# A change to a kernel

A Trainium2 kernel in raw Bass. Each change is traced through the code before it is run; then its result is given, and at the end why.

## The inputs

The reference program's inputs, by name, type and shape:

~~~text
x: float32 [128, 128, 256]
ctx_1024: float32 [128, 128, 256]
mask_1x1xSxS2_ik0: int32 [1, 1, 128, 128]
g_xattn: float32 [1]
g_ffn: float32 [1]
L0_xattn_Wv: float32 [256, 256]
L0_xattn_bv: float32 [256]
L0_xattn_Wk: float32 [256, 256]
L0_xattn_bk: float32 [256]
L0_xattn_Wq: float32 [256, 256]
L0_xattn_bq: float32 [256]
L0_xattn_Wo: float32 [256, 256]
L0_xattn_bo: float32 [256]
L0_ffn_weight: float32 [256, 256]
L0_ffn_aux_weight1: float32 [256, 256]
L0_ffn_aux_weight2: float32 [256, 256]
L0_ffn_bias: float32 [256]
~~~

## The kernel

This version passes the check below. Parts that the changes do not touch are left out, as marked.

~~~python
from contextlib import ExitStack
import concourse.bass as bass
from concourse import mybir
F32 = mybir.dt.float32
F32R = mybir.dt.float32r
BF16 = mybir.dt.bfloat16
I32 = mybir.dt.int32
ACT = mybir.ActivationFunctionType
ALU = mybir.AluOpType
AX = mybir.AxisListType
P = 128
E = 256
KT = E // P
H = 16
D = E // H
G = 4
ROWS = 2 * D
SLOTS = H // G
PAIR = 2
TOK = PAIR * P
X_RING = 8
Y_RING = 4
V_RING = 3
EPS = 1e-5
FAR = 2.0 ** 100
def gated_xattn_block(nc, x, ctx, mask, g_xattn, g_ffn, Wv, bv, Wk, bk, Wq, bq, Wo, bo,
                      W1, W2, W3, b_ffn, out):
    NP = x.shape[0] // PAIR
    NB = NP * PAIR
    END = NP - 6
    x_v = x.rearrange("(p b) s e -> s p b e", b=PAIR)
    ctx_v = ctx.rearrange("(p b) s e -> s p b e", b=PAIR)
    out_v = out.rearrange("(p b) s e -> s p b e", b=PAIR)
    with ExitStack() as stack:
        def sb(name, shape, dt=F32):
            return stack.enter_context(nc.sbuf_tensor(name, shape, dt))
        def psum(name, shape):
            return stack.enter_context(nc.psum_tensor(name, shape, F32))
        def sem(name):
            return stack.enter_context(nc.semaphore(name))
        ident = sb("ident", [P, P])
# ... lines 42 to 49 left out
        parity, one_row = sb("parity", [P, 2]), sb("one_row", [P, KT, 2])
# ... lines 51 to 59 left out
        ctx_T = sb("ctx_T", [P, KT, TOK])
        xn, yn = sb("xn", [P, PAIR, E]), sb("yn", [P, PAIR, E])
        xT, cT, yT, aT = (sb(n, [P, 2, KT, TOK], F32R) for n in ("xT", "cT", "yT", "aT"))
        q_aug = [sb(f"q_aug{i}", [P, PAIR, SLOTS, P]) for i in range(2)]
        k_aug = [sb(f"k_aug{i}", [P, PAIR, SLOTS, P]) for i in range(2)]
        v_ones = [sb(f"v_ones{i}", [P, PAIR, H, 2 * D]) for i in range(V_RING)]
        neg_max = [sb(f"neg_max{i}", [P, D + P]) for i in range(2)]
        probs = [sb(f"probs{i}", [P, G, SLOTS, P]) for i in range(2)]
        a_den = [sb(f"a_den{i}", [P, 2, KT, PAIR, P]) for i in range(2)]
        a_rows, den_wide, a_norm = (sb(n, [P, KT * TOK]) for n in ("a_rows", "den_wide", "a_norm"))
        den, den_r = sb("den", [P, 32]), sb("den_r", [P, 32])
        y = [sb(f"y{i}", [P, PAIR, E]) for i in range(Y_RING)]
        th = sb("th", [P, PAIR, E])
        stat6 = sb("stat6", [P, 3, PAIR, 6])
        stat2 = [sb(f"stat2{i}", [P, 2, PAIR, 2]) for i in range(2)]
        ln_t = sb("ln_t", [P, 5, 2 * PAIR])
        ln_v = sb("ln_v", [P, 5, PAIR])
        wT_s, w23_s, w123_s, wo_g = y[1], y[2], y[3], yn
        scratch_a = nc.dram_tensor("scratch_a", [2, P, KT * TOK], F32, kind="Internal").ap()
        scratch_r = nc.dram_tensor("scratch_r", [2 * G, KT * TOK], F32, kind="Internal").ap()
        ps_s = psum("ps_s", [P, G, SLOTS, P])
        ps_x = psum("ps_x", [P, SLOTS, P])
        ps_m = [psum(f"ps_m{i}", [P, 512]) for i in range(3)]
        BANK = {"cT": 1, "xT": 0, "k": 0, "q": 1, "v": 1, "yT": 2, "o": 2, "f": 2}
        def bank(name, p):
            if p == 0 and name == "xT":
                return ps_m[2]
            if p == 0 and name == "v":
                return ps_x[:].rearrange("p s q -> p (s q)")
            if p >= NP - 3 and name == "o" or p == NP - 1 and name == "yT":
                return ps_m[1]
            if p >= NP - 5 and name == "yT" or p == NP - 1 and name == "f":
                return ps_m[0]
            return ps_m[BANK[name]]
# ... lines 94 to 101 left out
        consts_ready, zeros_ready, ones_ready, spreads_ready, scales_ready, biases_ready = (sem(n) for n in (
            "consts_ready", "zeros_ready", "ones_ready", "spreads_ready", "scales_ready", "biases_ready"))
        w_high, wk_ready, wq_ready, wv_ready, far_ready, far_turned, farT_ready = (sem(n) for n in (
            "w_high", "wk_ready", "wq_ready", "wv_ready", "far_ready", "far_turned", "farT_ready"))
# ... lines 106 to 110 left out
         stat2_ready, recip_ready, a_norm_ready, aT_high, aT_ready, x_biased) = (sem(n) for n in (
             "ctx_turned", "cT_high", "cT_ready", "xT_done", "xT_high", "xT_ready", "yT_done", "yT_high", "yT_ready", "k_done",
             "k_ready", "q_done", "q_ready", "v_done", "v_ready", "o_done", "y_ready", "f_done", "f_kept", "f_biased", "th_ready",
             "th_gated", "res_ready", "stat1_ready", "stat2_ready", "recip_ready", "a_norm_ready", "aT_high", "aT_ready",
             "x_biased"))
        xn_ready, yn_ready = sem("xn_ready"), sem("yn_ready")
        (s_done, max_ready, max_turned, q_ready2, t_done, t_masked, probs_ready, pv_done, a_ready) = (sem(n) for n in (
            "s_done", "max_ready", "max_turned", "q_ready2", "t_done", "t_masked", "probs_ready", "pv_done", "a_ready"))
        ln_step, ln_v_step, x_step, y_step = sem("ln_step"), sem("ln_v_step"), sem("x_step"), sem("y_step")
        IDENT = 2
        RSTD = 8
        block = stack.enter_context(nc.Block())
        def wait(eng, semaphore, value):
            if value > 0:
                eng.wait_ge(semaphore, value)
        def is_pair(p):
            return 0 <= p < NP
        def is_batch(i):
            return 0 <= i < NB
        def yn_of(p):
            return ctx_in[0] if p == NP - 1 else yn
        def yT_of(p):
            return xT if p == NP - 1 else yT
        def th_of(p):
            return xn if p == NP - 1 else th
        def flat(a):
            return a.rearrange("p a b -> p (a b)")
        def heads_of(slot):
            return [(j, (slot // 2) * 2 * G + 2 * j + slot % 2) for j in range(G)]
        @block.sync
        def _(sp):
            def load_weight(dst, src, landed):
                sp.dma_start(dst[:], src.rearrange("(k p) n -> p k n", p=P)).then_inc(landed, 16)
            def load_column(dst, src, landed):
                sp.dma_start(dst[:], src.rearrange("(k p) -> p k", p=P), allow_slow_non_contiguous=True).then_inc(landed, 16)
            def load_x(p):
                wait(sp, y_ready, p - X_RING + 1)
                sp.dma_start(x_in[p % X_RING][:], x_v[:, p]).then_inc(x_landed[p % X_RING], 16)
            def load_ctx(p):
                wait(sp, ctx_turned, p - 1)
                if p == 0:
                    sp.dma_start(ctx_in[0][:], ctx_v[:, 0]).then_inc(ctx_landed[0], 16)
                    return
                for a in range(G):
                    rows = slice(a * 32, (a + 1) * 32)
                    sp.dma_start(ctx_in[p % 2][rows].rearrange("c n (b e) -> c (n b) e", e=64),
                                 ctx[PAIR * p:PAIR * (p + 1), :, a * 64:(a + 1) * 64].rearrange("n (b c) e -> c (n b) e", c=32)
                                 ).then_inc(ctx_landed[p % 2], 16)
            def load_first():
# ... lines 160 to 167 left out
                for r in range(G):
                    sp.dma_start(mask_4[r * ROWS:(r + 1) * ROWS], mask[0, 0].rearrange("(c i) k -> i c k", i=ROWS)).then_inc(mask_landed, 16)
                load_ctx(1)
                load_x(2)
                for j, src in enumerate((g_xattn, g_ffn)):
                    sp.dma_start(gates[:, j:j + 1], src.rearrange("(a n) -> a n", a=1).to_broadcast([P, 1])).then_inc(gates_landed, 16)
            def wo_rows(src, m):
                return src.rearrange("(m j a d) n -> m a j d n", m=KT, a=2, d=D)[m]
            def load_later():
                for dst, src in ((w2_s, W2), (w3_s, W3), (w1_s, W1)):
                    load_weight(dst, src, ffn_landed)
                for m in range(KT):
                    for a in range(2):
                        sp.dma_start(wo_raw[a * 64:(a + 1) * 64, m, :], wo_rows(Wo, m)[a]).then_inc(out_landed, 16)
                        sp.dma_start(bv_c[a * 64:(a + 1) * 64, m:m + 1],
                                     bv.rearrange("(m j a d) -> m a j d", m=KT, a=2, d=D)[m, a].unsqueeze(2),
                                     allow_slow_non_contiguous=True).then_inc(out_landed, 16)
                sp.dma_start(bo_raw[:], bo.rearrange("(a n) -> a n", a=1)).then_inc(out_landed, 16)
                sp.dma_start(bf_wide[:], b_ffn.rearrange("(a n) -> a n", a=1).to_broadcast([P, E])).then_inc(bf_landed, 16)
                load_ctx(2)
                load_x(3)
            def write_reciprocals(p):
                sp.wait_ge(recip_ready, p + 1)
                wait(sp, wide_landed, 16 * p)
                sp.dma_start(scratch_r, den_r[:]).then_inc(r_landed, 16)
            def read_wide(p):
                sp.wait_ge(r_landed, 16 * (p + 1))
                wait(sp, a_norm_ready, p)
                sp.dma_start(den_wide[:], scratch_r.unsqueeze(1).to_broadcast([2 * G, D, KT * TOK])).then_inc(wide_landed, 16)
            def write_a(p):
                sp.wait_ge(a_ready, 2 * p + 2)
                wait(sp, a_landed, 16 * p)
                sp.dma_start(scratch_a.rearrange("a r c -> r a c"),
                             a_den[p % 2][:].rearrange("p a m n q -> p a (m n q)")).then_inc(sa_landed, 16)
            def read_den(p):
                sp.wait_ge(a_ready, 2 * p + 2)
                wait(sp, recip_ready, p)
                for a in range(2):
                    sp.dma_start(den[a * 64:(a + 1) * 64], a_den[p % 2][D::ROWS, a].rearrange("j m n q -> j (m n q)")).then_inc(den_landed, 16)
            def read_a(p):
                sp.wait_ge(sa_landed, 16 * (p + 1))
                wait(sp, a_norm_ready, p)
                rows = scratch_a.rearrange("a (j r) c -> (a j) r c", j=G)
                sp.dma_start(a_rows[:], rows[:, 0:D, :]).then_inc(a_landed, 16)
            def store(p):
                sp.wait_ge(res_ready, p + 1)
                sp.dma_start(out_v[:, p], y[p % Y_RING][:]).then_inc(y_stored[p % Y_RING], 16)
            load_first()
            load_later()
            for t in range(NP):
                if is_pair(t - 7):
                    store(t - 7)
                if is_pair(t + 3):
                    load_ctx(t + 3)
                if is_pair(t - 2):
                    read_den(t - 2)
                    write_a(t - 2)
                if is_pair(t + 4):
                    load_x(t + 4)
                if is_pair(t - 2):
                    write_reciprocals(t - 2)
                    read_a(t - 2)
                    read_wide(t - 2)
            y3, y2, y1, last = NP - 4, NP - 3, NP - 2, NP - 1
            store(NP - 7)
            read_den(y1)
            write_a(y1)
            write_reciprocals(y1)
            read_a(y1)
# ... lines 237 to 251 left out
        def _(pool):
            for tile, value in ((c_eps, EPS), (c_minus_half, -0.5)):
                nc.gpsimd.memset(tile[:], value)
            nc.gpsimd.memset(ident[:], 0.0).then_inc(consts_ready, 1)
            pool.wait_ge(consts_ready, 1)
            nc.gpsimd.affine_select(out=ident[:], in_=ident[:], compare_op=ALU.not_equal, fill=1.0, base=0,
                                    pattern=[[-1, P]], channel_multiplier=1).then_inc(consts_ready, 1)
            def rstd(run):
                vp, r, a, b, nm = (ln_t[:, j, :] for j in range(5))
                moments = stat2[run % 2][:].rearrange("p a b z -> p (a b) z")
                mean, var = moments[:, :, 0], moments[:, :, 1]
                nc.gpsimd.tensor_tensor(vp, var, c_eps[:], ALU.add).then_inc(ln_step, 1)
                pool.wait_ge(ln_step, RSTD * run + 1)
                nc.gpsimd.tensor_tensor(r, vp, c_minus_half[:], ALU.pow).then_inc(ln_step, 1)
                pool.wait_ge(ln_step, RSTD * run + 2)
                nc.gpsimd.tensor_tensor(a, r, r, ALU.mult).then_inc(ln_step, 1)
                pool.wait_ge(ln_step, RSTD * run + 3)
                nc.gpsimd.tensor_tensor(b, a, vp, ALU.mult).then_inc(ln_step, 1)
                pool.wait_ge(ln_step, RSTD * run + 4)
                nc.gpsimd.tensor_scalar(a, b, -0.5, 1.5, ALU.mult, ALU.add).then_inc(ln_step, 1)
                pool.wait_ge(ln_step, RSTD * run + 5)
                nc.gpsimd.tensor_tensor(r, r, a, ALU.mult).then_inc(ln_step, 1)
                pool.wait_ge(ln_step, RSTD * run + 6)
                nc.gpsimd.tensor_tensor(a, mean, r, ALU.mult).then_inc(ln_step, 1)
                pool.wait_ge(ln_step, RSTD * run + 7)
                nc.gpsimd.tensor_scalar(nm, a, -1.0, None, ALU.mult).then_inc(ln_step, 1)
                pool.wait_ge(ln_step, RSTD * run + 8)
            def normalise(which, dst, src, ready):
                for i in range(PAIR):
                    j = which * PAIR + i
                    nc.gpsimd.tensor_scalar(dst[:, i, :], src[:, i, :], ln_t[:, 1, j:j + 1], ln_t[:, 4, j:j + 1],
                                            ALU.mult, ALU.add).then_inc(ready, 1)
            def normalise_x(p):
                wait(pool, xT_done, p)
                pool.wait_ge(x_landed[p % X_RING], 16 * (p // X_RING + 1))
                normalise(0, xn, x_in[p % X_RING], xn_ready)
            def normalise_y(p):
                wait(pool, yT_done, p)
                pool.wait_ge(y_ready, p + 1)
                normalise(1, yn, y[p % Y_RING], yn_ready)
            def add_out_bias(p):
                if p == 0:
                    pool.wait_ge(bo_ready, 1)
                pool.wait_ge(xn_ready, PAIR * (p + 1))
                tile = x_in[p % X_RING][:]
                nc.gpsimd.tensor_tensor(tile, tile, bo_wide[:].unsqueeze(1).to_broadcast([P, PAIR, E]), ALU.add).then_inc(x_biased, 1)
            def low_of_ctx(p):
                pool.wait_ge(cT_high, p + 1)
                nc.gpsimd.tensor_tensor(flat(cT[:, 1]), flat(ctx_T[:]), flat(cT[:, 0]), ALU.subtract).then_inc(cT_ready, 1)
            def divide_a(p):
                pool.wait_ge(a_landed, 16 * (p + 1))
                pool.wait_ge(wide_landed, 16 * (p + 1))
                wait(pool, aT_ready, p)
                nc.gpsimd.tensor_tensor(a_norm[:], a_rows[:], den_wide[:], ALU.mult).then_inc(a_norm_ready, 1)
            def low_of_a(p):
                pool.wait_ge(aT_high, p + 1)
                wait(pool, o_done, p)
                nc.gpsimd.tensor_tensor(flat(aT[:, 1]), a_norm[:], flat(aT[:, 0]), ALU.subtract).then_inc(aT_ready, 1)
            def add_ffn_bias(p):
                if p == 0:
                    pool.wait_ge(bf_landed, 16)
                pool.wait_ge(f_kept, p + 1)
                nc.gpsimd.tensor_tensor(th[:], th[:], bf_wide[:].unsqueeze(1).to_broadcast([P, PAIR, E]), ALU.add).then_inc(f_biased, 1)
            def finish(p):
                pool.wait_ge(th_gated, p + 1)
                tile = flat(y[p % Y_RING][:])
                nc.gpsimd.tensor_tensor(tile, tile, flat(th[:]), ALU.add).then_inc(res_ready, 1)
            for i in range(2):
                nc.gpsimd.memset(neg_max[i][:], 0.0).then_inc(zeros_ready, 1)
            pool.wait_ge(stat1_ready, 1)
            rstd(0)
            normalise_x(0)
            nc.gpsimd.memset(ones_row[:], 1.0).then_inc(ones_ready, 1)
            nc.gpsimd.memset(v_ones[0][:].rearrange("p a b c -> p (a b c)"), 1.0).then_inc(ones_ready, 1)
            pool.wait_ge(stat1_ready, 2)
            rstd(1)
            normalise_x(1)
            for i in range(1, V_RING):
                nc.gpsimd.memset(v_ones[i][:].rearrange("p a b c -> p (a b c)"), 1.0).then_inc(ones_ready, 1)
            for t in range(NP):
                if t > 0 and is_pair(t + 1):
# ... lines 333 to 358 left out
            pool.wait_ge(ln_v_step, 1)
            nc.gpsimd.tensor_tensor(ln_v[:, 1, :], ln_v[:, 0, :], c_minus_half[:, 0:PAIR], ALU.pow).then_inc(ln_v_step, 1)
        @block.tensor
        def _(pe):
            PARTS = ((0, 0), (0, 1), (1, 0))
            TERMS = [(k, a, b) for k in range(KT) for a, b in PARTS]
            def transposes(dst, src):
                for k in range(KT):
                    for b in range(PAIR):
                        last = nc.tensor.transpose(dst[:, k * TOK + b * P:k * TOK + (b + 1) * P], src[:, b, k * P:(k + 1) * P], ident[:])
                return last
            def project_T(dst, w, src):
                for m in range(KT):
                    for n, (k, a, b) in enumerate(TERMS):
                        last = nc.tensor.matmul(dst[:, m * TOK:(m + 1) * TOK], w[:, a, k, m * P:(m + 1) * P], src[:, b, k, :],
                                                start=(n == 0), stop=(n == len(TERMS) - 1))
                return last
            def project(dst, src, w):
                for i in range(PAIR):
                    for n, (k, a, b) in enumerate(TERMS):
                        last = nc.tensor.matmul(dst[:, i * E:(i + 1) * E], src[:, a, k, i * P:(i + 1) * P], w[:, b, k, :],
                                                start=(n == 0), stop=(n == len(TERMS) - 1))
                return last
            def turn_first_ctx():
                pe.wait_ge(ctx_landed[0], 16)
                for k in range(KT):
                    for b in range(PAIR):
                        last = nc.tensor.transpose(bank("cT", 0)[:, k * TOK + b * P:k * TOK + (b + 1) * P],
                                                   ctx_in[0][:, b, k::KT], ident[:])
                last.then_inc(ctx_turned, 1)
            def turn_x(p):
                wait(pe, k_ready, p)
                pe.wait_ge(xn_ready, PAIR * (p + 1))
                transposes(bank("xT", p), xn).then_inc(xT_done, 1)
            def turn_y(p):
                if p < NP - 5:
                    pe.wait_ge(y_ready, p + 2)
                else:
                    pe.wait_ge(k_ready, NP)
                    wait(pe, yT_ready, p if p < NP - 1 else 0)
                pe.wait_ge(yn_ready, PAIR * (p + 1))
                transposes(bank("yT", p), yn_of(p)).then_inc(yT_done, 1)
            def make_k(p):
                if p == 0:
                    pe.wait_ge(wk_ready, 1)
                if p > 0:
                    pe.wait_ge(xT_ready, p + 1)
                pe.wait_ge(cT_ready, p + 1)
                project_T(bank("k", p), wk_s, cT).then_inc(k_done, 1)
            def make_q(p):
                if p == 0:
                    pe.wait_ge(wq_ready, 1)
                if p == 1:
                    pe.wait_ge(q_ready, 1)
                if p > 1:
                    pe.wait_ge(v_ready, p)
                pe.wait_ge(xT_ready, p + 1)
                project_T(bank("q", p), wq_s, xT).then_inc(q_done, 1)
# ... lines 417 to 430 left out
            def make_o(p):
                if p == 0:
                    pe.wait_ge(wo_ready, 1)
                if p < END + 2:
                    wait(pe, f_kept, p - 1)
                elif p == END + 2:
                    pe.wait_ge(f_biased, p - 1)
                else:
                    pe.wait_ge(v_ready, NP)
                    pe.wait_ge(y_ready, p)
                pe.wait_ge(aT_ready, p + 1)
                project(bank("o", p), aT, wo_s).then_inc(o_done, 1)
            def make_f(p):
                if p == 0:
                    pe.wait_ge(wf_ready, 1)
                if p < NP - 4:
                    pe.wait_ge(y_ready, p + 2)
                elif p < NP - 1:
                    pe.wait_ge(f_biased, p)
                pe.wait_ge(yT_ready, p + 1)
                project(bank("f", p), yT_of(p), wf_s).then_inc(f_done, 1)
            def scores(i):
                p, n = i // 2, i % 2
                pe.wait_ge(k_ready, p + 1)
                pe.wait_ge(q_ready, p + 1)
                wait(pe, t_masked, i - 1)
                for s in range(SLOTS):
                    for j in range(G):
                        rows = slice(j * ROWS, (j + 1) * ROWS)
                        nc.tensor.matmul(ps_s[:, j, s, :], q_aug[p % 2][rows, n, s, :], k_aug[p % 2][rows, n, s, :],
                                         start=(s == 0), stop=False, tile_position=(j * ROWS, 0), skip_group_check=True)
                for r in range(G):
                    rows = slice(r * ROWS, (r + 1) * ROWS)
                    for c in range(G):
                        last = nc.tensor.matmul(ps_s[c * ROWS:(c + 1) * ROWS, r], ident_4[rows, :],
                                                far_4[rows, c, :].unsqueeze(1).to_broadcast([ROWS, SLOTS, P]), start=False, stop=True,
                                                tile_position=(r * ROWS, c * ROWS), skip_group_check=True)
                last.then_inc(s_done, 1)
            def turn_max(i):
                pe.wait_ge(max_ready, i + 1)
                if i == 0:
                    pe.wait_ge(farT_ready, 1)
                wait(pe, a_ready, i - 2 if i < NB - 1 else i - 1)
                for a in range(2):
                    last = nc.tensor.transpose(ps_x[:, a, :], neg_max[i % 2][:, a * D:a * D + P], ident[:])
                last.then_inc(max_turned, 1)
            def scores_T(i):
                p, n = i // 2, i % 2
                pe.wait_ge(q_ready2, i + 1)
                pe.wait_ge(max_ready, min(i + 2, NB))
                for s in range(SLOTS):
                    for j in range(G):
                        rows = slice(j * ROWS, (j + 1) * ROWS)
                        last = nc.tensor.matmul(ps_s[:, j, s, :], k_aug[p % 2][rows, n, s, :], q_aug[p % 2][rows, n, s, :],
                                                start=True, stop=True, tile_position=(j * ROWS, 0))
                last.then_inc(t_done, 1)
            def weigh_values(i):
                p, n = i // 2, i % 2
                pe.wait_ge(v_ready, p + 1)
                pe.wait_ge(probs_ready, i + 1)
                pe.wait_ge(q_ready2, i + 3 if i < NB - 3 else min(i + 2, NB))
                wait(pe, a_ready, i)
                for s in range(SLOTS):
                    for j, h in heads_of(s):
                        last = nc.tensor.matmul(ps_x[j * ROWS:(j + 1) * ROWS, s, :], v_ones[p % V_RING][:, n, h, :],
                                                probs[i % 2][:, j, s, :], start=True, stop=True, tile_position=(0, j * ROWS))
                last.then_inc(pv_done, 1)
            def turn_weight(w):
                for k in range(KT):
                    for j in range(KT):
                        last = nc.tensor.transpose(ps_m[2][:, j * E + k * P:j * E + (k + 1) * P], w[:, k, j * P:(j + 1) * P], ident[:])
                last.then_inc(product_done, 1)
            def multiply(w_T, rhs):
                for m in range(KT):
                    for k in range(KT):
                        last = nc.tensor.matmul(ps_m[2][:, m * E:(m + 1) * E], w_T[:, k, m * P:(m + 1) * P], rhs[:, k, :],
                                                start=(k == 0), stop=(k == KT - 1))
                last.then_inc(product_done, 1)
            def product(stage):
                if stage == 0:
                    pe.wait_ge(v_ready, 1)
                    pe.wait_ge(ffn_landed, 16 * 3)
                    turn_weight(w2_s)
                if stage == 1:
                    pe.wait_ge(product_kept, 1)
                    multiply(wT_s, w3_s)
                if stage == 2:
                    pe.wait_ge(product_kept, 2)
                    turn_weight(w1_s)
                if stage == 3:
                    pe.wait_ge(product_kept, 3)
                    multiply(wT_s, w23_s)
                if stage == 4:
                    pe.wait_ge(product_kept, 4)
                    pe.wait_ge(out_landed, 16 * (4 * KT + 1))
                    pe.wait_ge(bv_ready, 1)
                    pe.wait_ge(ones_ready, 1)
                    o = ps_m[2][:, 0:E]
                    nc.tensor.matmul(o, ones_row[:], bo_raw[:], start=True, stop=False)
                    for k in range(KT):
                        last = nc.tensor.matmul(o, bv_wide[:, k, :], wo_raw[:, k, :], start=False, stop=(k == KT - 1))
                    last.then_inc(bias_done, 1)
# ... lines 533 to 540 left out
            pe.wait_ge(far_ready, 1)
            nc.tensor.transpose(ps_x[:, 0, :], far[:], ident[:]).then_inc(far_turned, 1)
            turn_x(1)
            for t in range(NP):
                for half in range(2):
                    i = 2 * t + half
                    if is_batch(i - 1):
                        turn_max(i - 1)
                    if is_batch(i):
                        scores(i)
                    if is_batch(i - 3):
                        weigh_values(i - 3)
                    if half == 0:
                        if is_pair(t - 4):
# ... lines 555 to 574 left out
                        if is_pair(t - 5):
                            make_f(t - 5)
                        if is_pair(t + 2):
                            turn_x(t + 2)
                    product(i)
            y4, y3, y2, y1, last = (NP - n for n in range(5, 0, -1))
            turn_max(NB - 1)
            scores_T(NB - 1)
            weigh_values(NB - 2)
            make_o(y3)
            turn_y(y4)
            weigh_values(NB - 1)
            make_o(y2)
# ... lines 588 to 599 left out
        def _(act):
            def high(dst, src, done, count, ready):
                act.wait_ge(done, count)
                nc.scalar.activation(flat(dst[:, 0]), src, ACT.Copy).then_inc(ready, 1)
            def high_of_ctx(p):
                wait(act, k_done, p)
                wait(act, v_done, p)
                high(cT, flat(ctx_T[:]) if p > 0 else bank("cT", 0)[:], ctx_turned, p + 1, cT_high)
            def high_of_x(p):
                wait(act, q_done, p)
                high(xT, bank("xT", p)[:], xT_done, p + 1, xT_high)
            def high_of_y(p):
                wait(act, f_done, p if p < NP - 1 else 0)
                high(yT_of(p), bank("yT", p)[:], yT_done, p + 1, yT_high)
            def high_of_a(p):
                wait(act, o_done, p)
                high(aT, a_norm[:], a_norm_ready, p + 1, aT_high)
            def spread(dst, src, scale, bias, ready):
                for m in range(KT):
                    for a in range(2):
                        last = nc.scalar.activation(dst[:, :, 2 * m + a, :], src[:, m * TOK:(m + 1) * TOK].rearrange("p (n q) -> p n q", q=P),
                                                    ACT.Identity, bias=bias[:, m, a:a + 1], scale=scale[:, a:a + 1])
                last.then_inc(ready, 1)
            def spread_k(p):
                act.wait_ge(k_done, p + 1)
                wait(act, t_done, 2 * (p - 1))
                spread(k_aug[p % 2], bank("k", p), parity, k_bias, k_ready)
            def spread_q(p):
                act.wait_ge(q_done, p + 1)
                wait(act, t_done, 2 * (p - 1))
                spread(q_aug[p % 2], bank("q", p), q_scale, q_bias, q_ready)
            def keep_v(p):
                if p < V_RING:
                    act.wait_ge(ones_ready, p + 2)
                act.wait_ge(v_done, p + 1)
                wait(act, pv_done, 2 * (p - V_RING + 1))
                nc.scalar.activation(v_ones[p % V_RING][:].rearrange("p n h c -> p (n h) c")[:, :, 0:D],
                                     bank("v", p)[:].rearrange("p (g d) -> p g d", d=D), ACT.Copy).then_inc(v_ready, 1)
            def exponents(i):
                act.wait_ge(t_masked, i + 1)
                tile = probs[i % 2][:].rearrange("p j s q -> p (j s q)")
                nc.scalar.activation(tile, tile, ACT.Exp).then_inc(probs_ready, 1)
            def keep_a(i):
                p, n = i // 2, i % 2
                act.wait_ge(pv_done, i + 1)
                wait(act, sa_landed, 16 * (p - 1))
                wait(act, den_landed, 32 * (p - 1))
                nc.scalar.activation(a_den[p % 2][:, :, :, n, :].rearrange("p a m q -> p m a q"),
                                     ps_x[:].rearrange("p (m a) q -> p m a q", a=2), ACT.Copy).then_inc(a_ready, 1)
            def keep_f(p):
                act.wait_ge(f_done, p + 1)
                wait(act, res_ready, p)
                nc.scalar.activation(flat(th[:]), bank("f", p)[:], ACT.Copy).then_inc(f_kept, 1)
            def tanh(p):
                act.wait_ge(f_biased, p + 1)
                nc.scalar.activation(flat(th_of(p)[:]), flat(th_of(p)[:]), ACT.Tanh).then_inc(th_ready, 1)
            def gate(p):
                act.wait_ge(th_ready, p + 1)
                nc.scalar.activation(flat(th[:]), flat(th[:]), ACT.Copy, scale=tgates[:, 1:2]).then_inc(th_gated, 1)
            def load_rows(dst, src, landed):
                nc.scalar.dma_start(dst[:], src.rearrange("(p k) n -> p k n", k=KT)).then_inc(landed, 16)
            def split(dst, src, landed):
                act.wait_ge(landed, 16)
                nc.scalar.activation(flat(dst[:, 0]), flat(src[:]), ACT.Copy).then_inc(w_high, 1)
# ... lines 664 to 731 left out
        def _(dve):
            def setup_spreads():
                dve.wait_ge(consts_ready, IDENT)
                nc.vector.tensor_reduce(parity[:], ident[:].rearrange("p (j a d) -> p a j d", j=G, a=2), AX.XY, ALU.add)
                columns = ident[:].rearrange("p (j c) -> p c j", j=G)
                nc.vector.tensor_reduce(ident_sum[:], columns, AX.X, ALU.add)
                for m in range(KT):
                    for a in range(2):
                        last = nc.vector.tensor_reduce(one_row[:, m, a:a + 1], columns[:, 2 * m + a + D * (1 - a), :], AX.X, ALU.add)
                last.then_inc(spreads_ready, 1)
            def setup_biases():
                dve.wait_ge(spreads_ready, 1)
                nc.vector.tensor_copy(ident_4[:], ident_sum[:])
                dve.wait_ge(qk_bias_landed, 16 * 2)
                nc.vector.tensor_scalar(q_scale[:], parity[:], float(D) ** -0.5, None, ALU.mult).then_inc(scales_ready, 1)
                wide = [P, KT, 2]
                nc.vector.tensor_tensor(k_bias[:], bk_c[:].unsqueeze(2).to_broadcast(wide), parity[:].unsqueeze(1).to_broadcast(wide),
                                        ALU.mult).then_inc(scales_ready, 1)
                dve.wait_ge(scales_ready, 2)
                nc.vector.tensor_tensor(k_bias[:], k_bias[:], one_row[:], ALU.add)
                nc.vector.tensor_tensor(q_bias[:], bq_c[:].unsqueeze(2).to_broadcast(wide), q_scale[:].unsqueeze(1).to_broadcast(wide),
                                        ALU.mult).then_inc(biases_ready, 1)
            def rest(dst, src, high, count, ready):
                dve.wait_ge(high, count)
                nc.vector.tensor_tensor(flat(dst[:, 1]), flat(src[:]), flat(dst[:, 0]), ALU.subtract).then_inc(ready, 1)
            def setup_mask():
                dve.wait_ge(mask_landed, 16 * (1 + G))
                nc.vector.tensor_scalar(far_4[:].rearrange("p c k -> p (c k)"), mask_4[:].rearrange("p c k -> p (c k)"), 0, -FAR,
                                        ALU.is_equal, ALU.mult)
                nc.vector.tensor_scalar(far[:], mask_i[:], 0, -FAR, ALU.is_equal, ALU.mult).then_inc(far_ready, 1)
            def keep_far():
                dve.wait_ge(far_turned, 1)
                nc.vector.tensor_copy(far_T[:], ps_x[:, 0, :]).then_inc(farT_ready, 1)
            def keep_product(stage):
                if stage < 4:
                    dst = (wT_s, w23_s, wT_s, w123_s)[stage]
                    dve.wait_ge(product_done, stage + 1)
                    nc.vector.tensor_copy(flat(dst[:]), ps_m[2][:]).then_inc(product_kept, 1)
                if stage == 0:
                    dve.wait_ge(out_landed, 16 * (4 * KT + 1))
                    nc.vector.tensor_copy(bv_wide[:], bv_c[:].unsqueeze(2).to_broadcast([P, KT, P])).then_inc(bv_ready, 1)
                if stage == 3:
                    dve.wait_ge(gates_ready, 1)
                    nc.vector.tensor_scalar(flat(wo_g[:]), flat(wo_raw[:]), tgates[:, 0:1], None, ALU.mult).then_inc(out_weight, 1)
                if stage == 4:
                    dve.wait_ge(bias_done, 1)
                    nc.vector.tensor_scalar(bo_wide[:], ps_m[2][:, 0:E], tgates[:, 0:1], None, ALU.mult).then_inc(bo_ready, 1)
            def low(dst, src, high_ready, count, ready):
                dve.wait_ge(high_ready, count)
                nc.vector.tensor_tensor(flat(dst[:, 1]), src, flat(dst[:, 0]), ALU.subtract).then_inc(ready, 1)
            def turn_ctx(p):
                dve.wait_ge(ctx_landed[p % 2], 16 * G * (p // 2) + (16 if p % 2 == 0 else 16 * G))
                wait(dve, cT_ready, p)
                nc.vector.transpose(ctx_T[:].rearrange("p k (g c) -> p g k c", c=32),
                                    ctx_in[p % 2][:].rearrange("p n (b r k) -> p (n b) k r", k=KT, r=32)).then_inc(ctx_turned, 1)
            def low_of_ctx(p):
                low(cT, flat(ctx_T[:]) if p > 0 else bank("cT", 0)[:], cT_high, p + 1, cT_ready)
            def low_of_x(p):
                low(xT, bank("xT", p)[:], xT_high, p + 1, xT_ready)
            def low_of_y(p):
                low(yT_of(p), bank("yT", p)[:], yT_high, p + 1, yT_ready)
            def stats_of_x(p, i):
                dve.wait_ge(x_landed[p % X_RING], 16 * (p // X_RING + 1))
                wait(dve, stat1_ready, p - 1)
                nc.vector.bn_stats(stat6[:, p % 2, i, :], x_in[p % X_RING][:, i, :]).then_inc(x_step, 1)
            def moments_of_x(p):
                dve.wait_ge(x_step, PAIR * (p + 1))
                wait(dve, ln_step, RSTD * (p - 1))
                for i in range(PAIR):
                    last = nc.vector.bn_aggr(stat2[p % 2][:, 0, i, :], stat6[:, p % 2, i, :])
                last.then_inc(stat1_ready, 1)
            def maxima(i):
                dve.wait_ge(s_done, i + 1)
                wait(dve, max_turned, i - 1)
                out_v = neg_max[i % 2][:, D:].rearrange("p (j c) -> p j c", j=G)[:, :, 0:SLOTS]
                nc.vector.tensor_reduce(out_v, ps_s[:], AX.X, ALU.max, negate=True).then_inc(max_ready, 1)
            def append_max(i):
                dve.wait_ge(max_turned, i + 1)
                q = q_aug[i // 2 % 2][:, i % 2].rearrange("p (m a) q -> p m (a q)", a=2)
                rows = ps_x[:, 0:2, :].rearrange("p a q -> p (a q)").unsqueeze(1).to_broadcast([P, KT, 2 * P])
                nc.vector.tensor_tensor(q, q, rows, ALU.add).then_inc(q_ready2, 1)
            def mask_transposed(i):
                dve.wait_ge(t_done, i + 1)
                wait(dve, pv_done, i - 1)
                nc.vector.tensor_tensor(probs[i % 2][:].rearrange("p j s q -> p (j s) q"),
                                        ps_s[:].rearrange("p j s q -> p (j s) q"),
                                        far_T[:].unsqueeze(1).to_broadcast([P, G * SLOTS, P]), ALU.add).then_inc(t_masked, 1)
            def add_residual(p):
                dve.wait_ge(o_done, p + 1)
                dve.wait_ge(x_biased, p + 1)
                wait(dve, y_stored[p % Y_RING], 16 * (p // Y_RING))
                nc.vector.tensor_tensor(flat(y[p % Y_RING][:]), bank("o", p)[:], flat(x_in[p % X_RING][:]), ALU.add).then_inc(y_ready, 1)
            def moments_of_y(p):
                dve.wait_ge(y_ready, p + 1)
                dve.wait_ge(ln_step, RSTD * (p + 5))
                wait(dve, stat2_ready, p)
                for i in range(PAIR):
                    last = nc.vector.bn_stats(stat6[:, 2, i, :], y[p % Y_RING][:, i, :])
                last.then_inc(y_step, 1)
                dve.wait_ge(y_step, p + 1)
                for i in range(PAIR):
                    last = nc.vector.bn_aggr(stat2[p % 2][:, 1, i, :], stat6[:, 2, i, :])
                last.then_inc(stat2_ready, 1)
            def reciprocals(p):
                dve.wait_ge(den_landed, 32 * (p + 1))
                wait(dve, r_landed, 16 * p)
                nc.vector.reciprocal(den_r[:], den[:]).then_inc(recip_ready, 1)
            def divide_last_a(p):
                dve.wait_ge(a_landed, 16 * (p + 1))
                dve.wait_ge(wide_landed, 16 * (p + 1))
                dve.wait_ge(aT_ready, p)
                nc.vector.tensor_tensor(a_norm[:], a_rows[:], den_wide[:], ALU.mult).then_inc(a_norm_ready, 1)
            def low_of_last_a(p):
                low(aT, a_norm[:], aT_high, p + 1, aT_ready)
            def bias_f(p):
                if p == END:
                    dve.wait_ge(res_ready, p)
                dve.wait_ge(f_done, p + 1)
                if END < p < NP - 1:
                    dve.wait_ge(res_ready, p)
                nc.vector.tensor_tensor(flat(th_of(p)[:]).rearrange("p (a b) -> p a b", a=PAIR), bank("f", p)[:].rearrange("p (a b) -> p a b", a=PAIR),
                                        bf_wide[:].unsqueeze(1).to_broadcast([P, PAIR, E]), ALU.add).then_inc(f_biased, 1)
            def finish_last(p):
                dve.wait_ge(th_ready, p + 1)
                tile = flat(y[p % Y_RING][:])
                nc.vector.scalar_tensor_tensor(tile, flat(th_of(p)[:]), tgates[:, 1:2], tile, ALU.mult, ALU.add).then_inc(res_ready, 1)
            def normalise_last_y(p, meanwhile):
                dve.wait_ge(stat2_ready, p + 1)
                vp, r, a, b, nm = (ln_v[:, j, :] for j in range(5))
                mean, var = stat2[p % 2][:, 1, :, 0], stat2[p % 2][:, 1, :, 1]
                nc.vector.tensor_tensor(vp, var, c_eps[:, 0:PAIR], ALU.add).then_inc(ln_v_step, 1)
                bias_f(meanwhile)
                dve.wait_ge(ln_v_step, 2)
# ... lines 865 to 867 left out
                dve.wait_ge(ln_v_step, 4)
                nc.vector.tensor_scalar(a, b, -0.5, 1.5, ALU.mult, ALU.add).then_inc(ln_v_step, 1)
                dve.wait_ge(ln_v_step, 5)
                nc.vector.tensor_tensor(r, r, a, ALU.mult).then_inc(ln_v_step, 1)
# ... lines 872 to 876 left out
                for i in range(PAIR):
                    nc.vector.tensor_scalar(yn_of(p)[:, i, :], y[p % Y_RING][:, i, :], r[:, i:i + 1], nm[:, i:i + 1],
                                            ALU.mult, ALU.add).then_inc(yn_ready, 1)
            for i in range(2):
                nc.vector.memset(stat2[i][:].rearrange("p a b c -> p (a b c)"), 1.0)
# ... lines 882 to 896 left out
            stats_of_x(2, 1)
            moments_of_x(2)
            turn_ctx(1)
            low_of_ctx(1)
            low_of_x(1)
            keep_far()
            dve.wait_ge(zeros_ready, 2)
            for t in range(NP):
                if is_batch(2 * t - 1):
                    append_max(2 * t - 1)
                if t > 0 and is_pair(t + 1):
                    low_of_x(t + 1)
                if is_pair(t + 3):
                    stats_of_x(t + 3, 0)
                if is_batch(2 * t):
                    maxima(2 * t)
                if is_pair(t + 2):
                    turn_ctx(t + 2)
                if is_pair(t - 4):
                    add_residual(t - 4)
                if t == 3:
                    rest(wo_s, wo_g, out_high, 1, wo_ready)
                if is_batch(2 * t - 1):
                    mask_transposed(2 * t - 1)
                keep_product(2 * t)
                if is_batch(2 * t):
                    append_max(2 * t)
                if is_pair(t - 4):
                    moments_of_y(t - 4)
                if t > 0 and is_pair(t + 2):
                    moments_of_x(t + 2)
                if is_batch(2 * t + 1):
                    maxima(2 * t + 1)
                if is_pair(t - 2):
                    reciprocals(t - 2)
                if is_pair(t + 3):
                    stats_of_x(t + 3, 1)
                if is_pair(t - 5):
                    low_of_y(t - 5)
                if t == 3:
                    rest(wf_s, w123_s, out_high, 2, wf_ready)
                if is_batch(2 * t):
                    mask_transposed(2 * t)
                keep_product(2 * t + 1)
            y4, y3, y2, y1, last = (NP - n for n in range(5, 0, -1))
            append_max(NB - 1)
            reciprocals(y1)
            bias_f(END)
            mask_transposed(NB - 1)
            divide_last_a(y2)
            add_residual(y3)
            moments_of_y(y3)
# ... lines 949 to 976 left out
_INS = ["x", "ctx_1024", "mask_1x1xSxS2_ik0", "g_xattn", "g_ffn", "L0_xattn_Wv", "L0_xattn_bv", "L0_xattn_Wk",
        "L0_xattn_bk", "L0_xattn_Wq", "L0_xattn_bq", "L0_xattn_Wo", "L0_xattn_bo", "L0_ffn_weight",
        "L0_ffn_aux_weight1", "L0_ffn_aux_weight2", "L0_ffn_bias"]
def kernel(**inputs):
# ... lines 981 to 985 left out
    for name in _INS:
        a = np.ascontiguousarray(inputs[name])
        arrays[f"in_{name}"] = a
        args.append(nc.dram_tensor(f"in_{name}", a.shape, mybir.dt.from_np(a.dtype), kind="ExternalInput").ap())
    shape = np.shape(inputs["x"])
    args.append(nc.dram_tensor("out_0", shape, F32, kind="ExternalOutput").ap())
# ... lines 992 to 995 left out
~~~

## The check

Each version is built for the chip and then run in the instruction-level simulator with its race detector on. The run must end, and the outputs must be finite and agree with the reference within bounds. A version can fail by a data race, a semaphore race, a deadlock, NaN or inf, wrong values, a read of memory that it has not written, or a refusal by the build. The simulator fills memory that was never written with NaN and refuses most reads of bytes that still belong to an earlier tile.

## Change 1, to the kernel above

~~~diff
--- before.py
+++ after.py
@@ -63,7 +63,8 @@
         q_aug = [sb(f"q_aug{i}", [P, PAIR, SLOTS, P]) for i in range(2)]
         k_aug = [sb(f"k_aug{i}", [P, PAIR, SLOTS, P]) for i in range(2)]
         v_ones = [sb(f"v_ones{i}", [P, PAIR, H, 2 * D]) for i in range(V_RING)]
-        neg_max = [sb(f"neg_max{i}", [P, D + P]) for i in range(2)]
+        neg_max = sb("neg_max", [P, 2 * H])
+        max_T = [sb(f"max_T{i}", [P, 2 * H]) for i in range(2)]
         probs = [sb(f"probs{i}", [P, G, SLOTS, P]) for i in range(2)]
         a_den = [sb(f"a_den{i}", [P, 2, KT, PAIR, P]) for i in range(2)]
         a_rows, den_wide, a_norm = (sb(n, [P, KT * TOK]) for n in ("a_rows", "den_wide", "a_norm"))
@@ -77,6 +78,7 @@
         wT_s, w23_s, w123_s, wo_g = y[1], y[2], y[3], yn
         scratch_a = nc.dram_tensor("scratch_a", [2, P, KT * TOK], F32, kind="Internal").ap()
         scratch_r = nc.dram_tensor("scratch_r", [2 * G, KT * TOK], F32, kind="Internal").ap()
+        scratch_m = nc.dram_tensor("scratch_m", [2, 2 * H, P], F32, kind="Internal").ap()
         ps_s = psum("ps_s", [P, G, SLOTS, P])
         ps_x = psum("ps_x", [P, SLOTS, P])
         ps_m = [psum(f"ps_m{i}", [P, 512]) for i in range(3)]
@@ -114,8 +116,10 @@
              "th_gated", "res_ready", "stat1_ready", "stat2_ready", "recip_ready", "a_norm_ready", "aT_high", "aT_ready",
              "x_biased"))
         xn_ready, yn_ready = sem("xn_ready"), sem("yn_ready")
-        (s_done, max_ready, max_turned, q_ready2, t_done, t_masked, probs_ready, pv_done, a_ready) = (sem(n) for n in (
-            "s_done", "max_ready", "max_turned", "q_ready2", "t_done", "t_masked", "probs_ready", "pv_done", "a_ready"))
+        (s_done, max_ready, max_turned, t_done, t_masked, probs_ready, pv_done, a_ready) = (sem(n) for n in (
+            "s_done", "max_ready", "max_turned", "t_done", "t_masked", "probs_ready", "pv_done", "a_ready"))
+        max_stored = [sem(f"max_stored{i}") for i in range(2)]
+        max_landed = [sem(f"max_landed{i}") for i in range(2)]
         ln_step, ln_v_step, x_step, y_step = sem("ln_step"), sem("ln_v_step"), sem("x_step"), sem("y_step")
         IDENT = 2
         RSTD = 8
@@ -209,6 +213,15 @@
                 wait(sp, a_norm_ready, p)
                 rows = scratch_a.rearrange("a (j r) c -> (a j) r c", j=G)
                 sp.dma_start(a_rows[:], rows[:, 0:D, :]).then_inc(a_landed, 16)
+            def write_max(i):
+                sp.wait_ge(max_turned, i + 1)
+                sp.dma_start(scratch_m[i % 2].rearrange("h (g q) -> g h q", g=G), max_T[i % 2][:]).then_inc(max_stored[i % 2], 16)
+            def read_max(i):
+                sp.wait_ge(max_stored[i % 2], 16 * (i // 2 + 1))
+                heads = scratch_m[i % 2][0:H].rearrange("(j m a) q -> a j m q", j=G, a=2)
+                for a in range(2):
+                    slots = q_aug[i // 2 % 2][D * (1 - a)::ROWS, i % 2].rearrange("p (m a) q -> p a m q", a=2)
+                    sp.dma_start(slots[:, a], heads[a]).then_inc(max_landed[i % 2], 16)
             def store(p):
                 sp.wait_ge(res_ready, p + 1)
                 sp.dma_start(out_v[:, p], y[p % Y_RING][:]).then_inc(y_stored[p % Y_RING], 16)
@@ -221,12 +234,18 @@
                     load_ctx(t + 3)
                 if is_pair(t - 2):
                     read_den(t - 2)
+                write_max(2 * t)
+                if is_pair(t - 2):
                     write_a(t - 2)
                 if is_pair(t + 4):
                     load_x(t + 4)
+                read_max(2 * t)
+                write_max(2 * t + 1)
                 if is_pair(t - 2):
                     write_reciprocals(t - 2)
                     read_a(t - 2)
+                read_max(2 * t + 1)
+                if is_pair(t - 2):
                     read_wide(t - 2)
             y3, y2, y1, last = NP - 4, NP - 3, NP - 2, NP - 1
             store(NP - 7)
@@ -316,8 +335,7 @@
                 pool.wait_ge(th_gated, p + 1)
                 tile = flat(y[p % Y_RING][:])
                 nc.gpsimd.tensor_tensor(tile, tile, flat(th[:]), ALU.add).then_inc(res_ready, 1)
-            for i in range(2):
-                nc.gpsimd.memset(neg_max[i][:], 0.0).then_inc(zeros_ready, 1)
+            nc.gpsimd.memset(neg_max[:], 0.0).then_inc(zeros_ready, 1)
             pool.wait_ge(stat1_ready, 1)
             rstd(0)
             normalise_x(0)
@@ -453,6 +471,8 @@
                 p, n = i // 2, i % 2
                 pe.wait_ge(k_ready, p + 1)
                 pe.wait_ge(q_ready, p + 1)
+                if i == 1:
+                    pe.wait_ge(max_ready, 1)
                 wait(pe, t_masked, i - 1)
                 for s in range(SLOTS):
                     for j in range(G):
@@ -466,17 +486,9 @@
                                                 far_4[rows, c, :].unsqueeze(1).to_broadcast([ROWS, SLOTS, P]), start=False, stop=True,
                                                 tile_position=(r * ROWS, c * ROWS), skip_group_check=True)
                 last.then_inc(s_done, 1)
-            def turn_max(i):
-                pe.wait_ge(max_ready, i + 1)
-                if i == 0:
-                    pe.wait_ge(farT_ready, 1)
-                wait(pe, a_ready, i - 2 if i < NB - 1 else i - 1)
-                for a in range(2):
-                    last = nc.tensor.transpose(ps_x[:, a, :], neg_max[i % 2][:, a * D:a * D + P], ident[:])
-                last.then_inc(max_turned, 1)
             def scores_T(i):
                 p, n = i // 2, i % 2
-                pe.wait_ge(q_ready2, i + 1)
+                pe.wait_ge(max_landed[i % 2], 32 * (i // 2 + 1))
                 pe.wait_ge(max_ready, min(i + 2, NB))
                 for s in range(SLOTS):
                     for j in range(G):
@@ -488,7 +500,6 @@
                 p, n = i // 2, i % 2
                 pe.wait_ge(v_ready, p + 1)
                 pe.wait_ge(probs_ready, i + 1)
-                pe.wait_ge(q_ready2, i + 3 if i < NB - 3 else min(i + 2, NB))
                 wait(pe, a_ready, i)
                 for s in range(SLOTS):
                     for j, h in heads_of(s):
@@ -544,8 +555,6 @@
             for t in range(NP):
                 for half in range(2):
                     i = 2 * t + half
-                    if is_batch(i - 1):
-                        turn_max(i - 1)
                     if is_batch(i):
                         scores(i)
                     if is_batch(i - 3):
@@ -578,7 +587,6 @@
                             turn_x(t + 2)
                     product(i)
             y4, y3, y2, y1, last = (NP - n for n in range(5, 0, -1))
-            turn_max(NB - 1)
             scores_T(NB - 1)
             weigh_values(NB - 2)
             make_o(y3)
@@ -737,7 +745,7 @@
                 nc.vector.tensor_reduce(ident_sum[:], columns, AX.X, ALU.add)
                 for m in range(KT):
                     for a in range(2):
-                        last = nc.vector.tensor_reduce(one_row[:, m, a:a + 1], columns[:, 2 * m + a + D * (1 - a), :], AX.X, ALU.add)
+                        last = nc.vector.tensor_reduce(one_row[:, m, a:a + 1], columns[:, D * (1 - a), :], AX.X, ALU.add)
                 last.then_inc(spreads_ready, 1)
             def setup_biases():
                 dve.wait_ge(spreads_ready, 1)
@@ -802,14 +810,13 @@
                 last.then_inc(stat1_ready, 1)
             def maxima(i):
                 dve.wait_ge(s_done, i + 1)
-                wait(dve, max_turned, i - 1)
-                out_v = neg_max[i % 2][:, D:].rearrange("p (j c) -> p j c", j=G)[:, :, 0:SLOTS]
-                nc.vector.tensor_reduce(out_v, ps_s[:], AX.X, ALU.max, negate=True).then_inc(max_ready, 1)
-            def append_max(i):
-                dve.wait_ge(max_turned, i + 1)
-                q = q_aug[i // 2 % 2][:, i % 2].rearrange("p (m a) q -> p m (a q)", a=2)
-                rows = ps_x[:, 0:2, :].rearrange("p a q -> p (a q)").unsqueeze(1).to_broadcast([P, KT, 2 * P])
-                nc.vector.tensor_tensor(q, q, rows, ALU.add).then_inc(q_ready2, 1)
+                wait(dve, max_turned, i)
+                nc.vector.tensor_reduce(neg_max[:, 0:H].rearrange("p (j c) -> p j c", j=G), ps_s[:], AX.X, ALU.max,
+                                        negate=True).then_inc(max_ready, 1)
+            def turn_max(i):
+                dve.wait_ge(max_ready, i + 1)
+                wait(dve, max_stored[i % 2], 16 * (i // 2))
+                nc.vector.transpose(max_T[i % 2][:], neg_max[:]).then_inc(max_turned, 1)
             def mask_transposed(i):
                 dve.wait_ge(t_done, i + 1)
                 wait(dve, pv_done, i - 1)
@@ -900,10 +907,8 @@
             low_of_ctx(1)
             low_of_x(1)
             keep_far()
-            dve.wait_ge(zeros_ready, 2)
+            dve.wait_ge(zeros_ready, 1)
             for t in range(NP):
-                if is_batch(2 * t - 1):
-                    append_max(2 * t - 1)
                 if t > 0 and is_pair(t + 1):
                     low_of_x(t + 1)
                 if is_pair(t + 3):
@@ -912,6 +917,7 @@
                     maxima(2 * t)
                 if is_pair(t + 2):
                     turn_ctx(t + 2)
+                turn_max(2 * t)
                 if is_pair(t - 4):
                     add_residual(t - 4)
                 if t == 3:
@@ -919,18 +925,17 @@
                 if is_batch(2 * t - 1):
                     mask_transposed(2 * t - 1)
                 keep_product(2 * t)
-                if is_batch(2 * t):
-                    append_max(2 * t)
                 if is_pair(t - 4):
                     moments_of_y(t - 4)
                 if t > 0 and is_pair(t + 2):
                     moments_of_x(t + 2)
                 if is_batch(2 * t + 1):
                     maxima(2 * t + 1)
+                if is_pair(t + 3):
+                    stats_of_x(t + 3, 1)
+                turn_max(2 * t + 1)
                 if is_pair(t - 2):
                     reciprocals(t - 2)
-                if is_pair(t + 3):
-                    stats_of_x(t + 3, 1)
                 if is_pair(t - 5):
                     low_of_y(t - 5)
                 if t == 3:
@@ -939,7 +944,6 @@
                     mask_transposed(2 * t)
                 keep_product(2 * t + 1)
             y4, y3, y2, y1, last = (NP - n for n in range(5, 0, -1))
-            append_max(NB - 1)
             reciprocals(y1)
             bias_f(END)
             mask_transposed(NB - 1)
~~~

### Trace

1. Hunks in order.
 - `neg_max` becomes one [128,32] tile; `max_T` is two [128,32] tiles.
 - `scratch_m` [2,32,128] is new DRAM.
 - `q_ready2` goes; `max_stored` and `max_landed` arrive, two each.
 - SP gains `write_max` and `read_max`, placed between its old DMAs.
 - Pool's two memsets become one, so `zeros_ready` ends at 1.
 - `scores` gains `max_ready >= 1` at i = 1.
 - PE's `turn_max` goes, with its waits on `max_ready`, `farT_ready` and `a_ready`; `scores_T` waits on `max_landed`; `weigh_values` loses its `q_ready2` wait.
 - `one_row` takes column `D * (1 - a)`.
 - DVE's `maxima` waits on `max_turned >= i`; `append_max` goes; a DVE `turn_max` arrives; `stats_of_x(t + 3, 1)` moves ahead of `reciprocals`.

2. Do the indices agree? `maxima` puts head index h = 4j + s in column h. The Trainium skill's VectorE page says the DVE transpose works on 32×32 blocks, so `max_T[32g+h, q] = neg_max[32g+q, h]`. `write_max` views DRAM as `"h (g q) -> g h q"`, giving `scratch_m[h, 32g+q]`: row h over all 128 queries. `read_max` splits rows 0..15 as `(j m a)`, so h = 4j + 2m + a and s = 2m + a. The target is partition 32j + 16(1-a), slot 2m + a. The indices agree.

3. Does K carry a one there? `columns[:, c, :]` summed over j is 1 where p mod 32 = c; with c = 16(1-a) that is the row just found, for each m. The parity of `k_bias` is zero on that half, so `k_bias + one_row` gives exactly 1. In Q that half is `0 * in + 0` from `spread_q`, so `scores` sees no maximum, while `scores_T` adds the value from the DMA. The former add becomes a store over zero: the same value.

4. Shapes and legality. Both `max_T` and the `scratch_m` view hold 4096 elements; `[128,32]` against `[4,32,32]` resembles `write_reciprocals`, which the passing build accepts with `[128,32]` into `[8,512]`. The `read_max` sides are both [4,2,128], and partition step 32 is in dim 0. Columns 16..31 of `neg_max` are zeroed by Pool, and `dve.wait_ge(zeros_ready, 1)` matches its single increment. All 32 rows of `scratch_m` are written before a read. Space shrinks.

5. May `scores(i)` overwrite `ps_s` before `maxima(i-1)` has read it, now that PE's `turn_max` wait is gone? For i = 1 the new `max_ready >= 1` closes it. For i = 2, `t_masked >= 1` needs `mask_transposed(0)`, which DVE issues after `maxima(1)`; its input also needs `scores_T(0)`, which waited on `max_ready >= 2`. For i = 9, `t_masked >= 8` needs `scores_T(7)`, which waited on `max_ready >= 9`. The last i follows the same rule. Conversely `scores_T(i)` waits on `max_ready >= min(i+2, NB)`. Closed.

6. `ps_x` lost `farT_ready`. The next printed writer in the loop is `weigh_values(0)`, waiting on `probs_ready >= 1`, hence `mask_transposed(0)`, later than `keep_far` on DVE. Is `far_T` itself visible to that mask on the same engine? The skill's VectorE page warns that consecutive DVE instructions give no safe read-after-write. Here `maxima(0)` follows `keep_far`, and `turn_max(0)` waits on its completion with `max_ready >= 1`; the ScalarE/VectorE queue is strict FIFO per the PSUM page. The mask comes after that wait. `make_v(0)`, which also uses `ps_x`, is left out, but `product(0)` needs `v_ready` before the old first `turn_max`, so it did not depend on the removed call. Later `weigh_values` calls keep `a_ready >= i`, and nothing else reads `ps_x` any longer.

7. Single `neg_max`: `turn_max(i)` waits on `max_ready >= i+1`, and `maxima(i+1)` waits on `max_turned >= i+1`. Both RAW and WAR are closed.

8. `max_T[i%2]`: `turn_max(2)` waits for `max_stored[0] >= 16`, which is `write_max(0)`; `turn_max(9)` waits for `max_stored[1] >= 64`, writes 1, 3, 5, 7. Correct.

9. `scratch_m[i%2]`: `write_max(2)` does not itself wait for `read_max(0)`. It waits on `max_turned >= 3`, thus `maxima(2)`, `scores(2)`, `t_masked >= 1`, `scores_T(0)` and `max_landed[0] >= 32`. Both reads have landed. The same chain prevents `read_max(2)` from raising `max_landed[0]` before PE's wait for batch 0. `read_max(i)` waits on the full 16 of its write, so DMA completion order on SP is not assumed.

10. `q_aug`: `scores(i)` reads end at `s_done`, which leads to `maxima`, `turn_max`, `write_max`, `read_max`. The other batch occupies another n. `spread_q(p)` waits on `t_done >= 2(p-1)`, so both `scores_T` readers, and the DMAs they awaited, are finished. Closed.

11. Can SP stall the chain? In trip t, `read_den(t-2)` before `write_max(2t)` needs `a_ready >= 2t-2`, from `weigh_values(2t-3)`, issued on PE straight after `scores(2t)`; its mask was in DVE trip t-1. `load_x(t+4)` before `read_max(2t)` needs `y_ready >= t-3`, i.e. `add_residual(t-4)`. That follows `turn_max(2t)` on DVE and needs `make_o(t-4)` in the half-0 block, whereas `scores_T(2t)` needs `maxima(2t+1)` and so `scores(2t+1)`, a half later. No cycle.

12. `write_reciprocals(t-2)` before `read_max(2t+1)` needs `reciprocals(t-2)`, after `turn_max(2t+1)` on DVE; `write_max(2t+1)` was already issued, and `den_landed` comes from this trip's `read_den`. `read_a(t-2)` needs `divide_a(t-3)`, whose data came from SP trip t-1. Pool's loop order is left out; the printed dependencies show no need for `scores_T(2t+1)`. For t = 0 and 1 these branches are skipped, and `load_ctx(3)` needs only the preloop `turn_ctx(1)`.

13. Tail: `turn_max`, `write_max` and `read_max` run up to 2NP-1 inside the loops, so `scores_T(NB-1)` finds `max_landed[1] = 32*NP`. The moved `stats_of_x(t + 3, 1)` still follows `moments_of_x(t + 2)` and needs an x tile that SP issued a trip earlier.

14. No fault follows from the printed lines. The riskiest new access is the DMA store into `q_aug`, closed by `pe.wait_ge(max_landed[i % 2], 32 * (i // 2 + 1))` after it and the `s_done` chain before it. The remaining doubt is a stall involving the unseen Pool order. The version is expected to pass.

Verdict before the run: it passes the check (chance of passing: 82 in 100).

### Result

The version failed with a data race.

~~~text
PsumBankConflict: PSUM bank conflict (core 0): PE WRITE(ps_s) and the earlier DVE READ(ps_s) both use PSUM bank 0, partitions 0-31, and nothing orders them: the earlier instruction is DVE instruction #1217 and engine PE is only synchronized with DVE instructions through #1216.
Prior Instruction I-25613 : DVE TensorTensor wait:S[pv_done]>=125 out=[dt.float32@probs0_set:[[2048, 128], [1, 2048]]] in=[dt.float32@ps_s_set:[[2048, 128], [1, 2048]], dt.float32@far_T_set:[[128, 128], [0, 16], [1, 128]]] op=AluOpType.add  update:S[t_masked]++1
Current Instruction I-19258 :  PE Matmult wait:S[max_ready]>=128 out=[dt.float32@ps_s_set:[[2048, 128], [1, 128]]] in=[dt.float32@q_aug1_set+512:[[1024, 32], [1, 128]], dt.float32@k_aug1_set+512:[[1024, 32], [1, 128]]] start_tensor_calc=True stop_tensor_calc=True tile_size=(32, 128) tile_position=(0, 0) 
~~~

## Trying a fix

The PE write waits on `max_ready >= 128` and uses `q_aug1` at offset 512, so n = 1: `scores_T(127)`, the last batch. The DVE read, waiting on `pv_done >= 125` and filling `probs0`, is `mask_transposed(126)`. For earlier batches, `scores(i + 1)` precedes `scores_T(i)` on PE and waits on `t_masked >= i`. No `scores(128)` exists. Formerly `q_ready2 >= 128` came from `append_max(127)`, issued on DVE after `mask_transposed(126)`; its replacement, `max_landed`, descends from `turn_max(127)`, issued before that mask. Replacing the `q_ready2` wait in `scores_T` set the fault off. The last `scores_T` needs `t_masked >= NB - 1`. Placing it there guards the exact write. The other removed waits protected `ps_x` readers that are gone or still covered by `a_ready`.

~~~diff
--- before.py
+++ after.py
@@ -490,4 +490,6 @@
                 p, n = i // 2, i % 2
                 pe.wait_ge(max_landed[i % 2], 32 * (i // 2 + 1))
+                if i == NB - 1:
+                    pe.wait_ge(t_masked, NB - 1)
                 pe.wait_ge(max_ready, min(i + 2, NB))
                 for s in range(SLOTS):
~~~

The wait reaches 127 only when `mask_transposed(126)` has completed, so PE is synchronised with that read before `scores_T(127)` writes `ps_s`. The next increment of `t_masked` needs this very write, so the count cannot run ahead. No deadlock is expected: the former wait on `append_max(127)` already required all DVE work through that mask. The remaining risk is a later tail fault hidden by this stop, which seems small. Chance of passing: 90 in 100.

The patched version passed the check.

The pass confirms the missing order; the patched version was not run on a chip. It cures the fault and holds back only the last `scores_T`, as the kernel did before. By the printed lines, moving the last `turn_max` behind the mask on DVE would order the two as well, but that was not run and Pool's loop order is left out. The loop's calls of `scores_T` are left out too; that `scores(i + 1)` comes before `scores_T(i)` there follows from the printed wait on `max_ready >= i + 2`. The claim "`ps_x` readers that are gone or still covered by `a_ready`" is false: `keep_far` remains, covered through `probs_ready`, and the removed `max_ready` wait also protected `ps_s`.

## Why change 1 failed

The deciding rule, from the message and the Trainium skill's PSUM page, is that accesses by two engines to one bank and quadrant must be ordered. Before the change, the place of `append_max` in DVE's tail put the read by `mask_transposed(NB - 2)` under the `q_ready2` wait of `scores_T(NB - 1)`. A chip can be harmed: overlap gives wrong reads, and an early write replaces scores not yet masked.

The trace in hindsight. Step 5 went wrong. It asked whether `scores` may overwrite `ps_s` before `maxima` has read it; its answer to that is true, the last i included. The false part is the last word of its close, "Conversely `scores_T(i)` waits on `max_ready >= min(i+2, NB)`. Closed." The wait is there, but it does not close the case. `ps_s` has a second reader, `mask_transposed(i-1)`, which was never tested against `scores_T(i)`. The clamp at NB was taken as harmless.

Tracing the last DVE trip by hand would have shown it: `maxima(2 * t + 1)` and `turn_max(2 * t + 1)` both come before `mask_transposed(2 * t)`. Step 1 named the loss of `append_max`, but no step listed what `q_ready2` had ordered besides the data.

Step 13 checked that `max_landed[1] = 32*NP` is reached, but only as a question of hanging, not of what that value orders. Step 14's pass rests on the same gap.

To carry over. When a semaphore wait is replaced by one that rests on an earlier instruction of the same engine, list every access on that engine, read or write, that the old wait covered by queue order and the new one does not, and find what else orders it before the accesses behind the wait. Test the last trip separately where a count is clamped.
